# A change to a kernel

A Trainium2 kernel in raw Bass. Each change is traced through the code before it is run; then its result is given, and at the end why.

## The inputs

From the reference program:

~~~python
kernel_name = 'mk_prb_d2_jaxref_r8_2739e7'
~~~

The reference program's inputs, by name, type and shape:

~~~text
L0_attn_hidden_states: float32 [4, 512, 256]
L0_attn_w_qkv: float32 [768, 256]
L0_attn_b_qkv: float32 [768]
L0_attn_w_out: float32 [256, 256]
L0_attn_b_out: float32 [256]
L0_ffn_gate_weight: float32 [16, 256]
L0_ffn_w_gate: float32 [16, 256, 176]
L0_ffn_w_up: float32 [16, 256, 176]
L0_ffn_w_down: float32 [16, 176, 256]
L0_ffn_ws_gate: float32 [256, 352]
L0_ffn_ws_up: float32 [256, 352]
L0_ffn_ws_down: float32 [352, 256]
L1_attn_w_qkv: float32 [384, 256]
L1_attn_b_qkv: float32 [384]
L1_attn_w_out: float32 [256, 256]
L1_attn_b_out: float32 [256]
L1_ffn_W1: float32 [7, 256, 256]
L1_ffn_Wg: float32 [7, 256, 256]
L1_ffn_W2: float32 [7, 256, 256]
L1_ffn_Ws1: float32 [256, 256]
L1_ffn_Wsg: float32 [256, 256]
L1_ffn_Ws2: float32 [256, 256]
L1_ffn_gate_w: float32 [256, 7]
L1_ffn_gate_b: float32 [7]
L1_ffn_biases: float32 [7]
~~~

## The kernel

This version passes the check below. Parts that the changes do not touch are left out, as marked.

~~~python
import concourse.bass as bass
from concourse import mybir
from contextlib import ExitStack
P = 128
B, S, H = 4, 512, 256
T = B * S
TT = T // P
KH = H // P
QT = S // P
# ... lines 10 to 16 stand in the diff
NG, R, HD = 8, 4, 8
EPS = 1e-5
LN_COLS = 2 * (E0 + 1)
LN_COLS1 = 2 * (E1 + 1)
AW0 = KH * 3 * H + KH * H + KH * E0
AW1 = KH * (H + 2 * NG * HD) + KH * H + KH * (E1 + 1)
# ... lines 23 to 64 stand in the diff
        def carve(tensor):
            at = [0]
# ... lines 67 to 85 left out
        (w0_hi, w0_lo), _ = attention_weights(AW0, 3 * H, E0)
# ... lines 87 to 90 left out
        tr, tf = carve(work_r), carve(work_f)
# ... lines 92 to 98 left out
        tr, tf = carve(work_r), carve(work_f)
# ... lines 100 to 107 left out
        pt = [tf(R, S) for _ in range(2)]
        ot = tf(S)
# ... lines 110 to 128 stand in the diff
        s_dve, s_xb, s_ve, s_rt = sem("s_dve"), sem("s_xb"), sem("s_ve"), sem("s_rt")
        s_xn, s_xnT, s_xh, s_xl = sem("s_xn"), sem("s_xnT"), sem("s_xh"), sem("s_xl")
        s_lg, s_ex, s_exd = sem("s_lg"), sem("s_ex"), sem("s_exd")
        s_gw, s_gt, s_wt = sem("s_gw"), sem("s_gt"), sem("s_wt")
        s_lc, s_g0, s_g1 = sem("s_lc"), sem("s_g0"), sem("s_g1")
        a_pj, a_hi, a_lo, a_vt, a_vx = sem("a_pj"), sem("a_hi"), sem("a_lo"), sem("a_vt"), sem("a_vx")
        a_vh, a_vl, a_sc, a_m, a_n = sem("a_vh"), sem("a_vl"), sem("a_sc"), sem("a_m"), sem("a_n")
        a_e, a_r, a_p, a_pt, a_ph, a_pl = (sem(n) for n in ("a_e", "a_r", "a_p", "a_pt", "a_ph", "a_pl"))
        a_cx, a_ch, a_cl, a_o, a_y = (sem(n) for n in ("a_cx", "a_ch", "a_cl", "a_o", "a_y"))
# ... lines 138 to 143 stand in the diff
        b_km = sem("b_km")
        b_pv, b_ot, b_ox, b_rc, b_on, b_nt = (sem(n) for n in ("b_pv", "b_ot", "b_ox", "b_rc", "b_on", "b_nt"))
        b_nh, b_nl, b_o, b_y = (sem(n) for n in ("b_nh", "b_nl", "b_o", "b_y"))
        block = ctx.enter_context(nc.Block())
# ... lines 148 to 156 stand in the diff
            if s == NG + 1:
                return {"maxima": 1, "values": 4, "stack_k": 6, "stack_q": 9, "outputs": 14, "project": QT * R}
# ... lines 159 to 162 left out
        def _(sp):
            for b in range(B):
                sp.dma_start(x[:, b * QT:(b + 1) * QT, :],
                             x_in[b * S:(b + 1) * S, :].rearrange("(t p) h -> p t h", p=P)).then_inc(s_x[b], 16)
# ... lines 167 to 183 stand in the diff
        @block.gpsimd
        def _(pool):
            nc.gpsimd.memset(zero[:, 0:1], 0.0).then_inc(s_zero, 1)
            nc.gpsimd.memset(zero[:, 1:2], -0.5).then_inc(s_zero, 1)
            pool.wait_ge(s_zero, 2)
            def high(o, i):
                return nc.gpsimd.tensor_tensor(o, i, zero[:, 0:1].broadcast_to([P, i.shape[1]]), ALU.add)
# ... lines 191 to 196 left out
            def add_bias(layer):
                pool.wait_ge(s_xn, (layer + 1) * TT)
                nc.gpsimd.tensor_tensor(x[:], x[:], bo[layer].unsqueeze(1).broadcast_to([P, TT, H]),
                                        ALU.add).then_inc(s_xb, 1)
            def split_tile(layer, f, wh):
                fw_hi, fw_lo = fw[layer]
                high(fw_hi[:, f, :], raw[:, f * WS:(f + 1) * WS]).then_inc(s_wh, 1)
                pool.wait_ge(s_wh, wh)
                nc.gpsimd.tensor_tensor(fw_lo[:, f, :], raw[:, f * WS:f * WS + WT],
                                        fw_hi[:, f, 0:WT].bitcast(f32), ALU.subtract).then_inc(s_split, 1)
# ... lines 207 to 227 left out
            def key_copies(b, g):
                pool.wait_ge(b_ks, b * NG + (g + 1))
                for r in range(R):
# ... lines 231 to 255 stand in the diff
                nc.tensor.matmul(o, w_hi, x_hi, start=first, stop=False)
                nc.tensor.matmul(o, w_hi, x_lo, start=False, stop=False)
                return nc.tensor.matmul(o, w_lo, x_hi, start=False, stop=last)
            def tokens_t(layer, b):
                pe.wait_ge(s_xn, layer * TT + (b + 1) * QT)
# ... lines 261 to 265 left out
            def logits(layer, b, o):
                gate_hi, gate_lo = (w0_hi[2], w0_lo[2]) if layer == 0 else (w1_hi[2], w1_lo[2])
                tok = slice(b * S, (b + 1) * S)
# ... lines 269 to 278 left out
            def to_tokens(bank, y_hi, y_lo, w_hi, w_lo, first, last):
                for t in range(QT):
                    tok = slice(t * P, (t + 1) * P)
                    ins = mm3(psum[:, bank + t // 2, (t % 2) * H:(t % 2 + 1) * H], y_hi[:, tok], y_lo[:, tok],
                              w_hi, w_lo, first and t % 2 == 0, last and t % 2 == 1)
                return ins
            def gating_transposes(layer, cols):
                pe.wait_ge(s_gw, B + layer)
                for t in range(TT):
                    ins = nc.tensor.transpose(psum[:, 4 - layer + t // 4, (t % 4) * P:(t % 4 + 1) * P],
                                              gw[:, t * cols:t * cols + P].bitcast(f32), ident)
                ins.then_inc(s_gt, 1)
# ... lines 291 to 459 left out
            def stage(b, s, last):
# ... lines 461 to 463 left out
                for i in range(QT * R):
# ... lines 465 to 504 left out
                        stack_q(s + 1)
# ... lines 506 to 512 stand in the diff
                        logits(1, n, psum[:, 4 + n, :])
                if not front:
                    values(b, s - 1, QT - 2)
                    values(b, s - 1, QT - 1)
            def sequence(b, last):
# ... lines 518 to 524 stand in the diff
            tokens_t(1, 2)
            pe.wait_ge(s_split, SPLIT_A1)
# ... lines 527 to 539 left out
            pe.wait_ge(b_qs, 1)
            stage(0, 0, False)
# ... lines 542 to 554 stand in the diff
                                                  on[:, b * QT + t, k * P:(k + 1) * P], ident)
                    ins.then_inc(b_nt, 1)
            for b in range(B):
                tok = slice(b * S, (b + 1) * S)
                pe.wait_ge(b_nl, 2 * b + 2)
                for i in range(KH):
# ... lines 561 to 568 stand in the diff
                return nc.scalar.copy(o, i)
            def high_parts(layer, b):
                for k in range(KH):
                    act.wait_ge(s_xnT, layer * 2 * B + b * KH + k + 1)
                    copy(xt_hi[:, k, b * S:(b + 1) * S], psum[:, xt_bank(layer, b, k), :]).then_inc(s_xh, 1)
            def normalised(layer, b):
                act.wait_ge(s_nm, layer * B + b + 1)
                for t in range(b * QT, (b + 1) * QT):
                    nc.scalar.activation(xn[:, t, :], x[:, t, :], ACT.Identity, scale=rs[:, 4, t:t + 1],
                                         bias=rs[:, 7, t:t + 1]).then_inc(s_xn, 1)
# ... lines 579 to 581 left out
            def gating_exp(ne, count, n):
                act.wait_ge(s_ex, count)
                nc.scalar.activation(pr[:, 0:n, 0:ne], pr[:, 0:n, 0:ne], ACT.Exp).then_inc(s_exd, 1)
            def gating_weights(layer):
                act.wait_ge(s_gt, layer + 1)
                copy(wt[:, :].rearrange("p (a b) -> p a b", a=B), psum[:, 4 - layer:8 - layer, :]).then_inc(s_wt, 1)
# ... lines 588 to 665 left out
            def outputs(b, g):
# ... lines 667 to 669 left out
                copy(ot[:], psum[:, 7, :]).then_inc(b_ot, 1)
            def stage(b, s, last):
                back, stacks = s >= 1, not (last and s >= NG - 1)
# ... lines 673 to 681 stand in the diff
                            act.wait_ge(b_st, b * (2 * NG * QT) + ((g * QT + t) * 2 + h + 1))
                            if g * QT + t >= 2:
                                act.wait_ge(b_pv, b * (NG * QT) + (g * QT + t - 1))
                            nc.scalar.activation(pt[t % 2][:, 2 * h:2 * h + 2, :], psum[:, 3 + 2 * h:5 + 2 * h, :],
                                                 ACT.Exp, scale=float(HD) ** -0.5).then_inc(b_ex, 1)
# ... lines 687 to 715 left out
            logits(1, 1, psum[:, 5, :])
            stack_q(0, 1)
# ... lines 718 to 734 stand in the diff
            done = [0]
            def then(ins):
                done[0] += 1
                ins.then_inc(s_dve, 1)
                dve.wait_ge(s_dve, done[0])
# ... lines 740 to 748 left out
            def root(layer, b):
# ... lines 750 to 756 left out
                v.scalar_tensor_tensor(out=rs[:, 7, tiles], in0=mv[:, tiles, 0], scalar=-1.0, in1=rstd,
                                       op0=ALU.mult, op1=ALU.mult).then_inc(s_nm, 1)
            def low_parts(layer, b):
                for k in range(KH):
                    dve.wait_ge(s_xh, layer * 2 * B + b * KH + k + 1)
                    tok = slice(b * S, (b + 1) * S)
# ... lines 763 to 772 stand in the diff
                    v.tensor_copy(lg[:, :, 0:ne], logits).then_inc(s_lc, 1)
                else:
                    v.tensor_tensor(lg[:, :, 0:ne], logits, gate_b.unsqueeze(1).broadcast_to([P, TT, ne]),
                                    ALU.add).then_inc(s_lc, 1)
                dve.wait_ge(s_lc, layer + 1)
            def gating(layer, ne, top, count, tiles, n, chain, base):
                step = [0]
                assert layer == 1 or n == QT
                def then(ins):
                    step[0] += 1
                    ins.then_inc(chain, 1)
                    dve.wait_ge(chain, base + step[0])
# ... lines 785 to 790 left out
                def exponents():
                    if layer == 0:
                        then(v.tensor_copy(l, lg[:, tiles, 0:ne]))
                    then(v.reduce_max(sm5, l, AX.X))
                    v.tensor_tensor(p, l, col(sm5), ALU.subtract).then_inc(s_ex, 1)
# ... lines 796 to 824 left out
            def add_to_tokens(tiles, bank):
                return v.tensor_tensor(x[:, tiles, :], x[:, tiles, :],
                                       psum[:, bank:bank + 2, :].rearrange("p c (t h) -> p (c t) h", h=H), ALU.add)
# ... lines 828 to 939 left out
            def normalise(b, g):
# ... lines 941 to 944 left out
                v.tensor_tensor(on[:, bass.ts(b, QT), g * 32:(g + 1) * 32].rearrange("p t (r d) -> p t r d", d=HD),
                                o[:, :, 0:HD].rearrange("p (t r) d -> p t r d", r=R),
                                rec[:].rearrange("p (t r) -> p t r", r=R).unsqueeze(3).broadcast_to([P, QT, R, HD]),
# ... lines 948 to 965 stand in the diff
                    if s == NG + 1 and i == turn["values"] + 1:
# ... lines 967 to 987 left out
            v.memset(rec[:], 0.0).then_inc(b_on, 1)
# ... lines 989 to 998 stand in the diff
                stage(B - 1, s, True)
            normalise(B - 1, NG - 1)
            for n in range(2 * B):
                dve.wait_ge(b_nh, n + 1)
                b, k = n // KH, n % KH
                v.tensor_tensor(on_lo[:, k, b * S:(b + 1) * S], psum[:, n, :], on_hi[:, k, b * S:(b + 1) * S].bitcast(f32),
                                ALU.subtract).then_inc(b_nl, 1)
            dve.wait_ge(s_xb, 2)
# ... lines 1007 to 1013 stand in the diff
    from concourse.bass_utils import run_bass_kernel_spmd
    a = {k: np.ascontiguousarray(v) for k, v in inputs.items()}
    zeros = lambda *s: np.zeros(s, np.float32)
    def halves(w):
        return w.reshape(KH, P, -1).transpose(1, 0, 2).reshape(P, -1)
# ... lines 1019 to 1024 left out
    def ffn(gate, up, down, groups, nf, hidden_expert, experts):
        tiles = groups * nf
# ... lines 1027 to 1038 left out
    def wide(w):
        return w.transpose(1, 0, 2).reshape(H, -1)
    pad = G0 * NF0 * P - E0 * F0 - FS0
    ffn0 = ffn(np.concatenate([wide(a["L0_ffn_w_gate"]), a["L0_ffn_ws_gate"], zeros(H, pad)], 1),
# ... lines 1043 to 1052 stand in the diff
            for slot, part in enumerate((0, 0, 1)):
# ... lines 1054 to 1057 left out
                    selk[g * HD + d, part, g, 32 * r + slot * HD + d] = 1.0
    sel = np.concatenate([selq.reshape(P, -1), selk.reshape(P, -1)], 1)
# ... lines 1060 to 1067 stand in the diff
        const[:, P + 1 + E0 * E0 + e * E1:P + 1 + E0 * E0 + e * E1 + e] = 1.0
    bias = np.concatenate([columns(a["L0_attn_b_qkv"]), columns(a["L1_attn_b_qkv"]),
                           np.broadcast_to(a["L1_ffn_gate_b"], (P, E1)),
                           np.broadcast_to(a["L1_ffn_biases"], (P, E1)),
# ... lines 1072 to 1078 stand in the diff
        arrays[f"in_{name}"] = np.ascontiguousarray(value)
        args.append(nc.dram_tensor(f"in_{name}", value.shape, mybir.dt.float32, kind="ExternalInput").ap())
    args.append(nc.dram_tensor("out_0", (T, H), mybir.dt.float32, kind="ExternalOutput").ap())
# ... lines 1082 to 1084 left out
~~~

## The check

Each version is built for the chip and then run in the instruction-level simulator with its race detector on. The run must end, and the outputs must be finite and agree with the reference within bounds. A version can fail by a data race, a semaphore race, a deadlock, NaN or inf, wrong values, a read of memory that it has not written, or a refusal by the build. The simulator fills memory that was never written with NaN and refuses most reads of bytes that still belong to an earlier tile. The race detector takes semaphore waits and drains, with what follows from them, as order. Queue order serves between TensorE's matmuls and transposes, except in the row-tile case below; on another engine it does not order a compute instruction's write after an earlier compute instruction's read, whatever the distance. It also counts as data races, when nothing orders them, two engines on one PSUM bank and 32-partition quadrant, reads included; two matmuls from different row tiles of one tiling mode into one bank and quadrant; and two Pool instructions in which different Q7 cores both read or both write the same 16 partitions, the cores being counted from each operand's start partition. A wait on an engine's compute instruction covers its earlier compute instructions. Most reads of SBUF or PSUM bytes last written under another tensor's name are refused, padding included.

## Change 1, to the kernel above

~~~diff
--- before.py
+++ after.py
@@ -10,7 +10,11 @@
 E0, TOP0, F0, FS0 = 16, 4, 176, 352
 E1, TOP1, F1 = 7, 3, 256
 NF0, G0 = 5, 5
-NF1, G1 = 4, 4
+NFS1 = F1 // 128
+NB1 = T * TOP1 // P + E1 - 1
+WD = 2 * KH * P + H
+WE1 = KH * 2 * WD
+NCH1 = (E1 + 1) * KH
 WC = 2 * KH * P
 WT = WC + H
 WS = WT + P
@@ -23,42 +27,87 @@
 NSELQ = 2 * 4 * P
 NSELK = 2 * NG * P
 GATE_STEPS = 12
-CF = P + 1 + E0 * E0 + E1 * E1 + R
+CF0 = P + 1 + E0 * E0 + E1 * E1 + R
+NJ = T // P
+CF = CF0 + 2 * P + 16 + 80 + NJ
+SBUF0 = 16512
 BF = 6 + 3 + 2 * E1 + 2 * H
-def program(nc, x_in, aw0_in, aw1_in, sel_in, ffn0_in, ffn1_in, const_in, bias_in, out):
+def program(nc, x_in, aw0_in, aw1_in, sel_in, ffn0_in, moe1_in, const_in, bias_in, out):
     f32, f32r = mybir.dt.float32, mybir.dt.float32r
     ALU, ACT, AX = mybir.AluOpType, mybir.ActivationFunctionType, mybir.AxisListType
     ctx = ExitStack()
     with ctx:
-        def sb(name, shape, dt=f32):
-            return ctx.enter_context(nc.sbuf_tensor(name, shape, dt))
+        i32, u32 = mybir.dt.int32, mybir.dt.uint32
+        def place(name, col, shape, dt=f32):
+            return nc.alloc_sbuf_tensor_at(name, shape, dt, offset=SBUF0 + 4 * col)
         def sem(name):
             return ctx.enter_context(nc.semaphore(name))
-        x = sb("x", [P, TT, H])
-        xn = sb("xn", [P, TT, H])
-        xt_hi = sb("xt_hi", [P, KH, T], f32r)
-        xt_lo = sb("xt_lo", [P, KH, T], f32r)
-        wt = sb("wt", [P, T], f32r)
-        raw = sb("raw", [P, NF0 * WS])
-        awr = sb("awr", [P, max(2 * AW0, 2 * AW1 + NSELQ + NSELK)], f32r)
-        const = sb("const", [P, CF])
-        bias = sb("bias", [P, BF])
-        st = sb("st", [P, TT, 6])
-        mv = sb("mv", [P, TT, 2])
-        zero = sb("zero", [P, 2])
-        rs = sb("rs", [P, 8, TT])
-        lg = sb("lg", [P, TT, E0])
-        pr = sb("pr", [P, TT, E0])
-        rank = sb("rank", [P, TT, E0])
-        gw = sb("gw", [P, TT * LN_COLS + P], f32r)
-        work_r = sb("work_r", [P, 13824], f32r)
-        work_f = sb("work_f", [P, 7760])
+        XT, WT0, RAW, AWR = 4096, 12288, 14336, 18816
+        XN = AWR + 5664
+        WORK = XN + 4096
+        TAIL = WORK + 13824 + 7760
+        x = place("x", 0, [P, TT, H])
+        xt_hi = place("xt_hi", XT, [P, KH, T], f32r)
+        xt_lo = place("xt_lo", XT + 4096, [P, KH, T], f32r)
+        wt = place("wt", WT0, [P, T], f32r)
+        raw = place("raw", RAW, [P, NF0 * WS])
+        awr = place("awr", AWR, [P, 5664], f32r)
+        xn = place("xn", XN, [P, TT, H])
+        work_r = place("work_r", WORK, [P, 13824], f32r)
+        work_f = place("work_f", WORK + 13824, [P, 7760])
+        const = place("const", TAIL, [P, CF])
+        bias = place("bias", TAIL + 808, [P, BF])
+        st = place("st", TAIL + 1344, [P, TT, 6])
+        mv = place("mv", TAIL + 1440, [P, TT, 2])
+        zero = place("zero", TAIL + 1472, [P, 2])
+        rs = place("rs", TAIL + 1480, [P, 8, TT])
+        lg = place("lg", TAIL + 1608, [P, TT, E0])
+        pr = place("pr", TAIL + 1864, [P, TT, E0])
+        rank = place("rank", TAIL + 2120, [P, TT, E0])
+        gw = place("gw", TAIL + 2376, [P, TT * LN_COLS + P], f32r)
+        on = place("on", RAW, [P, TT, H])
+        slot = place("slot", TAIL + 2376, [P, TT * TOP1], i32)
+        wk = place("wk", TAIL + 2424, [P, TT * TOP1])
+        eid = place("eid", TAIL + 2472, [P, 64], i32)
+        r8 = place("r8", WT0, [P, TT, 8])
+        m8 = place("m8", WT0 + 128, [P, TT, 8])
+        i8 = place("i8", WT0 + 256, [P, TT, 8], u32)
+        fi = place("fi", WT0 + 384, [P, TT, TOP1])
+        oh = place("oh", WT0 + 432, [P, TT, TOP1, E1])
+        mask = place("mask", WT0 + 768, [P, TT, E1])
+        tmp = place("tmp", WT0 + 880, [P, TT, TOP1, E1])
+        scan = [place(f"scan{i}", WT0 + 1216 + 184 * i, [P, 25, E1]) for i in range(2)]
+        base = place("base", WT0 + 1584, [P, TT, E1])
+        small = place("small", WT0 + 1696, [P, 64])
+        cmpb = place("cmpb", WT0, [P, NB1 * E1])
+        stage1 = place("stage1", WT0, [P, 2, WD])
+        wexp = place("wexp", XN, [P, E1 * WE1], f32r)
+        wsh = place("wsh", AWR + 2 * AW1, [P, NFS1, 2, WD], f32r)
+        on_hi = place("on_hi", TAIL - 8192, [P, KH, T], f32r)
+        on_lo = place("on_lo", TAIL - 4096, [P, KH, T], f32r)
+        xb = place("xb", RAW, [P, 3, H])
+        xbh = place("xbh", RAW + 768, [P, 2, KH, P], f32r)
+        xbl = place("xbl", RAW + 1280, [P, 2, KH, P], f32r)
+        sgb = place("sgb", RAW + 1792, [P, 2, F1])
+        hb = place("hb", RAW + 2304, [P, 2, F1])
+        hbh = place("hbh", RAW + 2816, [P, 2, KH, P], f32r)
+        hbl = place("hbl", RAW + 3328, [P, 2, KH, P], f32r)
+        yb = place("yb", RAW + 3840, [P, 2, H])
+        yg = place("yg", XN, [P, TT * TOP1, H])
+        h1_hi = place("h1_hi", XN + 4 * WE1, [P, 4, S], f32r)
+        h1_lo = place("h1_lo", XN + 4 * WE1 + 2048, [P, 4, S], f32r)
+        sg1 = place("sg1", XN + 4 * WE1 + 4096, [P, 2, S])
+        hh1 = place("hh1", XN + 4 * WE1 + 5120, [P, 2, S])
         psum = ctx.enter_context(nc.psum_tensor("psum", [P, 8, 512], f32))
         ident = const[:, 0:P]
         kone = const[:, P:P + 1]
         low0 = const[:, P + 1:P + 1 + E0 * E0]
-        low1 = const[:, P + 1 + E0 * E0:CF - R]
-        head_rows = const[:, CF - R:CF]
+        low1 = const[:, P + 1 + E0 * E0:CF0 - R]
+        head_rows = const[:, CF0 - R:CF0]
+        before, ones = const[:, CF0:CF0 + P], const[:, CF0 + P:CF0 + 2 * P]
+        numbers = const[:, CF0 + 2 * P:CF0 + 2 * P + 16]
+        blocks = const[:, CF0 + 2 * P + 16:CF0 + 2 * P + 96]
+        fills = const[:, CF0 + 2 * P + 96:CF]
         bq0, bq1 = bias[:, 0:6], bias[:, 6:9]
         gate_b, route_b = bias[:, 9:9 + E1], bias[:, 9 + E1:9 + 2 * E1]
         bo = [bias[:, BF - (2 - i) * H:BF - (1 - i) * H] for i in range(2)]
@@ -110,19 +159,14 @@
         mx = tf(2, QT * R)
         rec = tf(QT * R)
         ks = tf(S)
-        tr = carve(work_r[:, 13824 - 2 * KH * T:13824])
-        on_hi, on_lo = tr(KH, T), tr(KH, T)
-        on = xn
         tf = carve(work_f)
-        fw = []
-        for nf in (NF0, NF1):
-            tiles = carve(work_r)(nf, WS + WT)
-            fw.append((tiles[:, :, 0:WS], tiles[:, :, WS:WS + WT]))
+        tiles = carve(work_r)(NF0, WS + WT)
+        fw = [(tiles[:, :, 0:WS], tiles[:, :, WS:WS + WT])]
         tr = carve(work_r[:, NF0 * (WS + WT):13824])
         h_hi, h_lo = tr(4, S), tr(4, S)
         sg, su, hh = tf(2, S), tf(2, S), tf(2, S)
         compared = [[work_f[:, a + i * n:a + (i + 1) * n] for i in range(2)]
-                    for a, n in ((KH * S + QT * S + 4 * QT, QT * E0 * E0), (6192, TT * E1 * E1))]
+                    for a, n in ((KH * S + QT * S + 4 * QT, QT * E0 * E0),)]
         s_x, s_c = [sem(f"s_xin{b}") for b in range(B)], sem("s_c")
         s_lt, s_lx, s_zero, s_nm = (sem(n) for n in ("s_lt", "s_lx", "s_zero", "s_nm"))
         s_raw, s_split, s_wh = sem("s_raw"), sem("s_split"), sem("s_wh")
@@ -138,6 +182,15 @@
         f_gu, f_s, f_p, f_h, f_hi, f_lo, f_dn, f_y = (
             [sem(f"{n}{i}") for i in range(2)] for n in ("f_gu", "f_s", "f_p", "f_h", "f_hi", "f_lo", "f_dn", "f_y"))
         s_out = sem("s_out")
+        m_mask, m_pre, m_tot, m_slot = sem("m_mask"), sem("m_pre"), sem("m_tot"), sem("m_slot")
+        m_init, m_scat = sem("m_init"), sem("m_scat")
+        m_raw, m_own, m_whi, m_wlo = [sem(f"m_raw{i}") for i in range(2)], sem("m_own"), sem("m_whi"), sem("m_wlo")
+        m_xb, m_st = [sem(f"m_xb{i}") for i in range(3)], [sem(f"m_st{i}") for i in range(2)]
+        m_tx, m_xh, m_xl, m_u, m_sg, m_h = (sem(n) for n in ("m_tx", "m_xh", "m_xl", "m_u", "m_sg", "m_h"))
+        m_th, m_hh, m_hl, m_d, m_y = (sem(n) for n in ("m_th", "m_hh", "m_hl", "m_d", "m_y"))
+        m_gat, m_fin = [sem(f"m_gat{b}") for b in range(B)], sem("m_fin")
+        xg = nc.dram_tensor("xg", (NB1 * P, H), f32, kind="Internal").ap()
+        yg_out = nc.dram_tensor("yg_out", (NB1 * P, H), f32, kind="Internal").ap()
         b_pj, b_kv, b_hi, b_lo, b_vt, b_va = (sem(n) for n in ("b_pj", "b_kv", "b_hi", "b_lo", "b_vt", "b_va"))
         b_sq, b_qs, b_sk, b_ks, b_sn, b_mx = (sem(n) for n in ("b_sq", "b_qs", "b_sk", "b_ks", "b_sn", "b_mx"))
         b_m1, b_m2, b_mt, b_qm, b_st, b_ex = (sem(n) for n in ("b_m1", "b_m2", "b_mt", "b_qm", "b_st", "b_ex"))
@@ -148,9 +201,10 @@
         SPLIT_A0 = 1
         SPLIT_F0 = SPLIT_A0
         SPLIT_A1 = SPLIT_F0 + G0 * NF0 + 1
-        SPLIT_F1 = SPLIT_A1
         def xt_bank(layer, b, k):
             return 2 * k + b if layer == 1 and b < 2 else 2 * b + k
+        def routes(b, s):
+            return isinstance(b, int) and b == 0 and s == NG
         def turns(s, following):
             if following and s == NG - 1:
                 return {"maxima": 1, "project": 4, "stack_k": 7, "stack_q": 10, "outputs": 14}
@@ -167,17 +221,45 @@
             sp.dma_start(const[:], const_in).then_inc(s_c, 16)
             sp.dma_start(bias[:], bias_in).then_inc(s_c, 16)
             sp.dma_start(raw[:, 0:AW0], aw0_in).then_inc(s_raw, 16)
+            sp.wait_ge(s_split, SPLIT_A0)
+            for r in range(0, NB1 * P, T):
+                n = min(T, NB1 * P - r)
+                sp.dma_start(xg[r:r + n, :], x_in[0:n, :]).then_inc(m_init, 16)
             with sp.Fori(0, G0) as g:
                 sp.wait_ge(s_split, g * NF0 + SPLIT_F0)
                 sp.dma_start(raw[:], ffn0_in[bass.ts(g, P), :]).then_inc(s_raw, 16)
             sp.wait_ge(s_split, SPLIT_F0 + G0 * NF0)
             sp.dma_start(raw[:, 0:AW1], aw1_in).then_inc(s_raw, 16)
             sp.dma_start(raw[:, AW1:AW1 + NSELQ + NSELK], sel_in).then_inc(s_raw, 16)
-            with sp.Fori(0, G1) as g:
-                sp.wait_ge(s_split, g * NF1 + SPLIT_F1)
-                sp.dma_start(raw[:, 0:NF1 * WS], ffn1_in[bass.ts(g, P), :]).then_inc(s_raw, 16)
+            def load_weights(n):
+                if n < 2:
+                    sp.wait_ge(m_slot, 1)
+                else:
+                    sp.wait_ge(m_wlo, n - 1)
+                sp.dma_start(stage1[:, n % 2, :], moe1_in[n * P:(n + 1) * P, :]).then_inc(m_raw[n % 2], 16)
+            def load_block(i):
+                if i == 0:
+                    sp.wait_ge(m_scat, 16 * TT * TOP1)
+                    sp.wait_ge(b_nt, 2 * B)
+                if i >= 3:
+                    sp.wait_ge(m_tx, i - 2)
+                sp.dma_start(xb[:, i % 3, :], xg[i * P:(i + 1) * P, :]).then_inc(m_xb[i % 3], 16)
+            for n in range(6):
+                load_weights(n)
+            for i in range(3):
+                load_block(i)
+            for n in range(6, 9):
+                load_weights(n)
+            for i in range(NB1 + 2):
+                if i + 3 < NB1:
+                    load_block(i + 3)
+                if i + 9 < NCH1:
+                    load_weights(i + 9)
+                if i >= 2:
+                    sp.wait_ge(m_y, i - 1)
+                    sp.dma_start(yg_out[(i - 2) * P:(i - 1) * P, :], yb[:, i % 2, :]).then_inc(m_st[i % 2], 16)
             for b in range(B):
-                sp.wait_ge(f_y[1], (G1 - 1) * B + b + 2)
+                sp.wait_ge(m_fin, b + 1)
                 sp.dma_start(out[b * S:(b + 1) * S, :].rearrange("(t p) h -> p t h", p=P),
                              x[:, b * QT:(b + 1) * QT, :]).then_inc(s_out, 16)
             sp.wait_ge(s_out, 16 * B)
@@ -231,25 +313,45 @@
                     ins = nc.gpsimd.tensor_tensor(km[g % 4][:, r, :], ks, head_rows[:, r:r + 1].broadcast_to([P, S]),
                                                   ALU.mult)
                 ins.then_inc(b_km, 1)
-            for g in range(NG):
-                key_copies(0, g)
-                if g == 1:
-                    add_bias(1)
-            with pool.Fori(1, B) as b:
+            def scatter(t, k):
+                nc.gpsimd.indirect_dma_start(xg, bass.IndirectOffsetOnAxis(ap=slot[:, t * TOP1 + k:t * TOP1 + k + 1], axis=0),
+                                             xn[:, t, :], None).then_inc(m_scat, 16)
+            def gather(t, k):
+                nc.gpsimd.indirect_dma_start(yg[:, t * TOP1 + k, :], None, yg_out,
+                                             bass.IndirectOffsetOnAxis(ap=slot[:, t * TOP1 + k:t * TOP1 + k + 1], axis=0)
+                                             ).then_inc(m_gat[t // QT], 16)
+            def chunk(n):
+                if n < E1 * KH:
+                    w = wexp[:, n * 2 * WD:(n + 1) * 2 * WD]
+                    return w[:, 0:WD], w[:, WD:2 * WD]
+                return wsh[:, n - E1 * KH, 0, :], wsh[:, n - E1 * KH, 1, :]
+            for b in range(B):
                 for g in range(NG):
                     key_copies(b, g)
-            pool.wait_ge(s_raw, (G0 + 4) * 16)
-            pool.wait_ge(b_st, 2 * B * NG * QT)
-            pool.wait_ge(s_gw, B + 1)
-            for f in range(NF1):
-                if (f + 1) * (WS + WT) > 13824 - 2 * KH * T:
-                    pool.wait_ge(b_o, B)
-                split_tile(1, f, 2 + G0 * NF0 + f + 1)
-            for g in range(1, G1):
-                pool.wait_ge(s_raw, g * 16 + (G0 + 4) * 16)
-                for f in range(NF1):
-                    pool.wait_ge(f_dn[1], g * (B * NF1) + (f + 1 - NF1))
-                    split_tile(1, f, g * NF1 + (2 + G0 * NF0 + f + 1))
+                    if b == 0 and g == 1:
+                        add_bias(1)
+                    u = b * NG + g - 12
+                    if u == 0:
+                        pool.wait_ge(m_slot, 1)
+                        pool.wait_ge(m_init, 16 * -(-NB1 * P // T))
+                    if 0 <= u < TT:
+                        for k in range(TOP1):
+                            scatter(u, k)
+            pool.wait_ge(m_scat, 16 * TT * TOP1)
+            for n in range(NCH1):
+                w_hi, w_lo = chunk(n)
+                if n < 2:
+                    pool.wait_ge(m_raw[n], 16)
+                    high(w_hi, stage1[:, n, :]).then_inc(m_own, 1)
+                    pool.wait_ge(m_own, n + 1)
+                else:
+                    pool.wait_ge(m_whi, n - 1)
+                nc.gpsimd.tensor_tensor(w_lo, stage1[:, n % 2, :], w_hi.bitcast(f32), ALU.subtract).then_inc(m_wlo, 1)
+            for i in range(2):
+                pool.wait_ge(m_st[i], 16 * (NB1 // 2))
+            for t in range(TT):
+                for k in range(TOP1):
+                    gather(t, k)
         @block.tensor
         def _(pe):
             def mm3(o, w_hi, w_lo, x_hi, x_lo, first, last):
@@ -506,7 +608,15 @@
                     if i == turn["outputs"] and s >= 2:
                         if stacks:
                             pe.wait_ge(b_qs, b * NG + (s + 2))
+                        if routes(b, s):
+                            pe.wait_ge(m_tot, 1)
                         outputs_t(b, s - 2)
+                    if routes(b, s) and i == 12:
+                        pe.wait_ge(b_qs, b * NG + (s + 2))
+                        pe.wait_ge(m_mask, 1)
+                        m = mask[:].rearrange("p t e -> p (t e)")
+                        nc.tensor.matmul(psum[:, 0, 0:TT * E1], before, m, start=True, stop=True)
+                        nc.tensor.matmul(psum[:, 0, 256:256 + TT * E1], ones, m, start=True, stop=True).then_inc(m_pre, 1)
                     if s == 0 and i in (3, 6, 9, 12):
                         n = (3, 6, 9, 12).index(i)
                         pe.wait_ge(s_xl, 2 * B + (6 if n < 2 else 8))
@@ -518,7 +628,6 @@
                 for s in range(2, NG + (1 if last else 2)):
                     stage(b, s, last)
                 if last:
-                    gating_transposes(1, LN_COLS1)
                     pe.wait_ge(b_on, b * NG + NG)
                     outputs_t(b, NG - 1)
             tokens_t(1, 1)
@@ -542,13 +651,12 @@
             logits_by_token(1)
             pe.wait_ge(s_lc, 2)
             stage(0, 1, False)
-            with pe.Fori(0, B - 1) as b:
+            sequence(0, False)
+            with pe.Fori(1, B - 1) as b:
                 sequence(b, False)
             sequence(B - 1, True)
             pe.wait_ge(b_on, B * NG + 1)
             for b in range(B):
-                if b == 1:
-                    pe.wait_ge(s_wt, 2)
                 for k in range(KH):
                     for t in range(QT):
                         ins = nc.tensor.transpose(psum[:, 2 * b + k, t * P:(t + 1) * P],
@@ -561,8 +669,92 @@
                     ins = to_tokens(2 * b, on_hi[:, i, tok], on_lo[:, i, tok], w1_hi[1][:, i, :], w1_lo[1][:, i, :],
                                     i == 0, i == KH - 1)
                 ins.then_inc(b_o, 1)
-            pe.wait_ge(b_y, 2)
-            feed_forward(1, NF1, G1, SPLIT_F1, lambda: pe.wait_ge(b_y, B))
+            def block_t(i):
+                pe.wait_ge(m_xb[i % 3], 16 * (i // 3 + 1))
+                if i < 2:
+                    pe.wait_ge(b_y, 2)
+                else:
+                    pe.wait_ge(m_xl, i - 1)
+                for c in range(KH):
+                    ins = nc.tensor.transpose(psum[:, 2 + i % 2, c * P:(c + 1) * P], xb[:, i % 3, c * P:(c + 1) * P], ident)
+                ins.then_inc(m_tx, 1)
+            def block_up(i, off):
+                if i < E1:
+                    pe.wait_ge(m_wlo, KH * (i + 1))
+                pe.wait_ge(m_xl, i + 1)
+                if i >= 2:
+                    pe.wait_ge(m_h, i - 1)
+                for c in range(KH):
+                    hi, lo = (wexp[:, bass.ds(off + (c * 2 + q) * WD, 2 * F1)] for q in range(2))
+                    nc.tensor.matmul(psum[:, i % 2, :], xbh[:, i % 2, c, :], hi, start=c == 0, stop=False)
+                    nc.tensor.matmul(psum[:, i % 2, :], xbh[:, i % 2, c, :], lo, start=False, stop=False)
+                    ins = nc.tensor.matmul(psum[:, i % 2, :], xbl[:, i % 2, c, :], hi, start=False, stop=c == KH - 1)
+                ins.then_inc(m_u, 1)
+            def hidden_t(i):
+                pe.wait_ge(m_h, i + 1)
+                if i < 2:
+                    pe.wait_ge(b_y, 3)
+                else:
+                    pe.wait_ge(m_hl, i - 1)
+                for c in range(KH):
+                    ins = nc.tensor.transpose(psum[:, 4 + i % 2, c * P:(c + 1) * P], hb[:, i % 2, c * P:(c + 1) * P], ident)
+                ins.then_inc(m_th, 1)
+            def block_down(i, off):
+                pe.wait_ge(m_hl, i + 1)
+                if i < 2:
+                    pe.wait_ge(b_y, B)
+                else:
+                    pe.wait_ge(m_y, i - 1)
+                for c in range(KH):
+                    hi, lo = (wexp[:, bass.ds(off + ((c * 2 + q) * WD + 2 * F1), H)] for q in range(2))
+                    o = psum[:, 6 + i % 2, 0:H]
+                    nc.tensor.matmul(o, hbh[:, i % 2, c, :], hi, start=c == 0, stop=False)
+                    nc.tensor.matmul(o, hbh[:, i % 2, c, :], lo, start=False, stop=False)
+                    ins = nc.tensor.matmul(o, hbl[:, i % 2, c, :], hi, start=False, stop=c == KH - 1)
+                ins.then_inc(m_d, 1)
+            offs = {}
+            block_t(0)
+            block_t(1)
+            for i in range(NB1 + 2):
+                if i < NB1:
+                    offs[i] = pe.value_load(eid[0:1, i:i + 1], min_val=0, max_val=(E1 - 1) * WE1)
+                    block_up(i, offs[i])
+                if 0 <= i - 1 < NB1:
+                    hidden_t(i - 1)
+                if i + 2 < NB1:
+                    block_t(i + 2)
+                if i >= 2:
+                    block_down(i - 2, offs[i - 2])
+            def shared_up(j):
+                k, f = j // NFS1, j % NFS1
+                if j == 0:
+                    pe.wait_ge(m_wlo, NCH1)
+                    pe.wait_ge(m_h, NB1)
+                    pe.wait_ge(m_xl, NB1)
+                if j >= 2:
+                    pe.wait_ge(f_h[1], j - 1)
+                tok = slice(k * S, (k + 1) * S)
+                for c in range(2):
+                    for i in range(KH):
+                        col = slice((c * KH + i) * P, (c * KH + i + 1) * P)
+                        ins = mm3(psum[:, 2 * c + j % 2, :], wsh[:, f, 0, col], wsh[:, f, 1, col],
+                                  xt_hi[:, i, tok], xt_lo[:, i, tok], i == 0, i == KH - 1)
+                ins.then_inc(f_gu[1], 1)
+            def shared_down(j):
+                k, f = j // NFS1, j % NFS1
+                pe.wait_ge(f_lo[1], j + 1)
+                if j == 0:
+                    pe.wait_ge(m_y, NB1)
+                elif f == 0:
+                    pe.wait_ge(f_y[1], k)
+                to_tokens(6, h1_hi[:, j % 4, :], h1_lo[:, j % 4, :], wsh[:, f, 0, WC:WT], wsh[:, f, 1, WC:WT],
+                          f == 0, f == NFS1 - 1).then_inc(f_dn[1], 1)
+            shared_up(0)
+            shared_up(1)
+            for j in range(B * NFS1):
+                if j + 2 < B * NFS1:
+                    shared_up(j + 2)
+                shared_down(j)
         @block.scalar
         def _(act):
             def copy(o, i):
@@ -673,9 +865,9 @@
                 following = not last and s >= 1
                 if s >= 2:
                     outputs(b, s - 2)
-                if last and s == NG:
-                    gating_exp(E1, B + 1, TT)
                 for t in range(QT):
+                    if isinstance(b, int) and (b, s, t) == (0, 2, 1):
+                        gating_exp(E1, B + 1, TT)
                     if back:
                         g = s - 1
                         for h in range(2):
@@ -718,17 +910,68 @@
             for b in range(2, B):
                 logits(1, b, psum[:, 4 + b, :])
             stage(0, 1, False)
-            with act.Fori(0, B - 1) as b:
+            for s in range(2, NG + 2):
+                stage(0, s, False)
+            with act.Fori(1, B - 1) as b:
                 for s in range(2, NG + 2):
                     stage(b, s, False)
             for s in range(2, NG + 1):
                 stage(B - 1, s, True)
-            gating_weights(1)
+            def weights_high(n):
+                act.wait_ge(m_raw[n % 2], 16 * (n // 2 + 1))
+                if n >= 11:
+                    act.wait_ge(b_o, B)
+                if n < E1 * KH:
+                    o = wexp[:, n * 2 * WD:n * 2 * WD + WD]
+                else:
+                    o = wsh[:, n - E1 * KH, 0, :]
+                copy(o, stage1[:, n % 2, :]).then_inc(m_whi, 1)
             for n in range(2 * B):
                 act.wait_ge(b_nt, n + 1)
                 b, k = n // KH, n % KH
                 copy(on_hi[:, k, b * S:(b + 1) * S], psum[:, n, :]).then_inc(b_nh, 1)
-            feed_forward(1, NF1, G1)
+            for n in range(2, 6):
+                weights_high(n)
+            def block_high(i):
+                act.wait_ge(m_tx, i + 1)
+                if i >= 2:
+                    act.wait_ge(m_u, i - 1)
+                copy(xbh[:, i % 2].rearrange("p c t -> p (c t)"), psum[:, 2 + i % 2, 0:H]).then_inc(m_xh, 1)
+            def block_silu(i):
+                act.wait_ge(m_u, i + 1)
+                if i >= 2:
+                    act.wait_ge(m_h, i - 1)
+                nc.scalar.activation(sgb[:, i % 2, :], psum[:, i % 2, 0:F1], ACT.Silu).then_inc(m_sg, 1)
+            def hidden_high(i):
+                act.wait_ge(m_th, i + 1)
+                if i >= 2:
+                    act.wait_ge(m_d, i - 1)
+                copy(hbh[:, i % 2].rearrange("p c t -> p (c t)"), psum[:, 4 + i % 2, 0:F1]).then_inc(m_hh, 1)
+            def block_out(i):
+                act.wait_ge(m_d, i + 1)
+                if i >= 2:
+                    act.wait_ge(m_st[i % 2], 16 * (i // 2))
+                copy(yb[:, i % 2, :], psum[:, 6 + i % 2, 0:H]).then_inc(m_y, 1)
+            block_high(0)
+            block_high(1)
+            for n in range(6, 9):
+                weights_high(n)
+            for i in range(NB1 + 2):
+                if i + 9 < NCH1:
+                    weights_high(i + 9)
+                if i < NB1:
+                    block_silu(i)
+                if 0 <= i - 1 < NB1:
+                    hidden_high(i - 1)
+                if i + 2 < NB1:
+                    block_high(i + 2)
+                if i >= 2:
+                    block_out(i - 2)
+            for j in range(B * NFS1):
+                act.wait_ge(f_gu[1], j + 1)
+                nc.scalar.activation(sg1[:, j % 2, :], psum[:, j % 2, :], ACT.Silu).then_inc(f_s[1], 1)
+                act.wait_ge(f_h[1], j + 1)
+                copy(h1_hi[:, j % 4, :], hh1[:, j % 2, :]).then_inc(f_hi[1], 1)
         @block.vector
         def _(dve):
             v = nc.vector
@@ -763,10 +1006,11 @@
                     v.tensor_tensor(xt_lo[:, k, tok], psum[:, xt_bank(layer, b, k), :], xt_hi[:, k, tok].bitcast(f32),
                                     ALU.subtract).then_inc(s_xl, 1)
             def take_logits(layer, ne):
-                ne1 = ne + 1
-                then(v.memset(gw[:].bitcast(mybir.dt.uint32), 0))
-                then(v.memset(gw[:, 0:TT * 2 * ne1].rearrange("p (t c) -> p t c", c=2 * ne1)[:, :, ne:ne1].bitcast(f32),
-                              1.0))
+                if layer == 0:
+                    ne1 = ne + 1
+                    then(v.memset(gw[:].bitcast(mybir.dt.uint32), 0))
+                    then(v.memset(gw[:, 0:TT * 2 * ne1].rearrange("p (t c) -> p t c", c=2 * ne1)[:, :, ne:ne1].bitcast(f32),
+                                  1.0))
                 dve.wait_ge(s_lx, layer + 1)
                 logits = psum[:, 4:8, :].rearrange("p b (t e) -> p (b t) e", e=P)[:, :, 0:ne]
                 if layer == 0:
@@ -948,18 +1192,19 @@
                                 ALU.mult).then_inc(b_on, 1)
             def stage(b, s, last):
                 front, following = not (last and s == NG), not last and s >= 1
-                if not front:
-                    exponents, comparisons, weights = gating(1, E1, TOP1, B + 1, slice(0, TT), TT, s_g1, 0)
-                    exponents()
                 turn = turns(s, following)
+                first = isinstance(b, int) and b == 0
                 for i in range(QT * R):
+                    if first and 3 <= s < NG:
+                        next(to_mask, None)
+                    if routes(b, s) and i == 13:
+                        place_totals()
+                    if first and s > NG:
+                        next(to_slots, None)
                     if i == turn["maxima"] + 1 and s >= 1:
                         dve.wait_ge(b_mt, b * NG + s)
                         v.tensor_tensor(qm[(s - 1) % 2], psum[:, 0, :], qs[(s - 1) % 2].bitcast(f32),
                                         ALU.add).then_inc(b_qm, 1)
-                        if not front:
-                            comparisons()
-                            weights()
                     if front:
                         dve.wait_ge(b_sn, b * NP + (s * QT * R + i + 1))
                         v.reduce_max(mx[:, s % 2, i:i + 1], psum[:, 1 + i % 2, :], AX.X).then_inc(b_mx, 1)
@@ -989,10 +1234,132 @@
             values_by_key(0, psum[:, 3, :])
             low_parts(1, B - 2)
             low_parts(1, B - 1)
+            def note(ins):
+                done[0] += 1
+                ins.then_inc(s_dve, 1)
+            def noted():
+                dve.wait_ge(s_dve, done[0])
+            pe1, mx1, sm1 = pr[:, :, 0:E1], rs[:, 5, :], rs[:, 6, :]
+            per_token = lambda c: c.unsqueeze(2).broadcast_to([P, TT, E1])
+            cnt, nblk, first_block = scan[0][:, 24, :], small[:, 0:E1], small[:, 16:16 + E1]
+            def exponents1():
+                then(v.reduce_max(mx1, lg[:, :, 0:E1], AX.X))
+                v.tensor_tensor(pe1, lg[:, :, 0:E1], per_token(mx1), ALU.subtract).then_inc(s_ex, 1)
+            def mask_steps():
+                note(v.memset(r8[:], -3.0e38))
+                yield
+                dve.wait_ge(s_exd, B + 1)
+                note(v.reduce_sum(sm1, pe1, AX.X))
+                yield
+                noted()
+                note(v.reciprocal(mx1, sm1))
+                yield
+                noted()
+                note(v.tensor_tensor(pe1, pe1, per_token(mx1), ALU.mult))
+                yield
+                noted()
+                note(v.tensor_tensor(r8[:, :, 0:E1], pe1, route_b.unsqueeze(1).broadcast_to([P, TT, E1]), ALU.add))
+                yield
+                noted()
+                for t in range(TT):
+                    note(v.max(m8[:, t, :], r8[:, t, :]))
+                    yield
+                    noted()
+                    note(v.max_index(i8[:, t, :], m8[:, t, :], r8[:, t, :]))
+                    yield
+                noted()
+                note(v.tensor_copy(fi[:], i8[:, :, 0:TOP1]))
+                yield
+                noted()
+                note(v.tensor_tensor(oh[:].rearrange("p t k e -> p (t k) e"),
+                                     fi[:].rearrange("p t k -> p (t k)").unsqueeze(2).broadcast_to([P, TT * TOP1, E1]),
+                                     numbers[:, 0:E1].unsqueeze(1).broadcast_to([P, TT * TOP1, E1]), ALU.is_equal))
+                yield
+                noted()
+                v.reduce_sum(mask[:], oh[:].rearrange("p t k e -> p t e k"), AX.X).then_inc(m_mask, 1)
+                yield
+            def slot_steps():
+                yield
+                noted()
+                for n, d in enumerate((1, 2, 4, 8)):
+                    a, c = scan[n % 2], scan[(n + 1) % 2]
+                    note(v.tensor_tensor(c[:, 8:25, :], a[:, 8:25, :], a[:, 8 - d:25 - d, :], ALU.add))
+                    yield
+                    noted()
+                cb = tmp[:].rearrange("p t k e -> p (t k e)")[:, 0:E1 * NJ].rearrange("p (e j) -> p e j", j=NJ)
+                note(v.tensor_tensor(cb, cnt.unsqueeze(2).broadcast_to([P, E1, NJ]),
+                                     fills.unsqueeze(1).broadcast_to([P, E1, NJ]), ALU.is_gt))
+                yield
+                noted()
+                note(v.reduce_sum(nblk, cb, AX.X))
+                yield
+                noted()
+                ce = cb.rearrange("p e j -> p (e j)")[:, 0:E1 * E1].rearrange("p (a b) -> p a b", b=E1)
+                note(v.tensor_tensor(ce, low1.rearrange("p (a b) -> p a b", b=E1),
+                                     nblk.unsqueeze(1).broadcast_to([P, E1, E1]), ALU.mult))
+                yield
+                noted()
+                note(v.reduce_sum(first_block, ce, AX.X))
+                yield
+                noted()
+                note(v.tensor_tensor(base[:], base[:], scan[0][:, 8:24, :], ALU.add))
+                yield
+                noted()
+                note(v.scalar_tensor_tensor(out=base[:], in0=first_block.unsqueeze(1).broadcast_to([P, TT, E1]),
+                                            scalar=float(P), in1=base[:], op0=ALU.mult, op1=ALU.add))
+                yield
+                noted()
+                note(v.tensor_tensor(tmp[:], oh[:], base[:].unsqueeze(2).broadcast_to([P, TT, TOP1, E1]), ALU.mult))
+                yield
+                noted()
+                note(v.reduce_sum(fi[:], tmp[:], AX.X))
+                yield
+                noted()
+                note(v.tensor_copy(slot[:], fi[:].rearrange("p t k -> p (t k)")))
+                yield
+                note(v.tensor_tensor(tmp[:], oh[:], pe1.unsqueeze(2).broadcast_to([P, TT, TOP1, E1]), ALU.mult))
+                yield
+                noted()
+                weight = wk[:].rearrange("p (t k) -> p t k", k=TOP1)
+                note(v.reduce_sum(weight, tmp[:], AX.X))
+                yield
+                noted()
+                note(v.reduce_sum(mx1, weight, AX.X))
+                yield
+                noted()
+                note(v.reciprocal(sm1, mx1))
+                yield
+                noted()
+                note(v.tensor_tensor(weight, weight, sm1.unsqueeze(2).broadcast_to([P, TT, TOP1]), ALU.mult))
+                yield
+                at = cmpb[0:1, :].rearrange("p (b e) -> p b e", e=E1)
+                noted()
+                note(v.tensor_tensor(at, blocks[0:1, 0:NB1].unsqueeze(2).broadcast_to([1, NB1, E1]),
+                                     first_block[0:1].unsqueeze(1).broadcast_to([1, NB1, E1]), ALU.is_ge))
+                yield
+                noted()
+                note(v.reduce_sum(small[0:1, 0:NB1], at, AX.X))
+                yield
+                noted()
+                v.tensor_scalar(eid[0:1, 0:NB1], small[0:1, 0:NB1], -1.0, float(WE1), ALU.add, ALU.mult).then_inc(m_slot, 1)
+                yield
+            def place_totals():
+                note(v.memset(scan[0][:], 0.0))
+                note(v.memset(scan[1][:], 0.0))
+                noted()
+                dve.wait_ge(m_pre, 1)
+                note(v.tensor_copy(scan[0][:, 9:25, :], psum[:, 0, 256:256 + TT * E1].rearrange("p (t e) -> p t e", e=E1)))
+                v.tensor_copy(base[:], psum[:, 0, 0:TT * E1].rearrange("p (t e) -> p t e", e=E1)).then_inc(m_tot, 1)
+                dve.wait_ge(m_tot, 1)
+            to_mask, to_slots = mask_steps(), slot_steps()
             stage(0, 0, False)
             take_logits(1, E1)
-            stage(0, 1, False)
-            with dve.Fori(0, B - 1) as b:
+            exponents1()
+            for s in range(1, NG + 2):
+                stage(0, s, False)
+            for _ in to_slots:
+                pass
+            with dve.Fori(1, B - 1) as b:
                 for s in range(2, NG + 2):
                     stage(b, s, False)
             for s in range(2, NG + 1):
@@ -1007,7 +1374,56 @@
             for b in range(B):
                 dve.wait_ge(b_o, b + 1)
                 add_to_tokens(slice(b * QT, (b + 1) * QT), 2 * b).then_inc(b_y, 1)
-            feed_forward(1, NF1, G1)
+            def block_low(i):
+                dve.wait_ge(m_xh, i + 1)
+                v.tensor_tensor(xbl[:, i % 2].rearrange("p c t -> p (c t)"), psum[:, 2 + i % 2, 0:H],
+                                xbh[:, i % 2].rearrange("p c t -> p (c t)").bitcast(f32), ALU.subtract).then_inc(m_xl, 1)
+            def block_hidden(i):
+                dve.wait_ge(m_sg, i + 1)
+                if i >= 2:
+                    dve.wait_ge(m_th, i - 1)
+                v.tensor_tensor(hb[:, i % 2, :], sgb[:, i % 2, :], psum[:, i % 2, F1:2 * F1], ALU.mult).then_inc(m_h, 1)
+            def hidden_low(i):
+                dve.wait_ge(m_hh, i + 1)
+                v.tensor_tensor(hbl[:, i % 2].rearrange("p c t -> p (c t)"), psum[:, 4 + i % 2, 0:F1],
+                                hbh[:, i % 2].rearrange("p c t -> p (c t)").bitcast(f32), ALU.subtract).then_inc(m_hl, 1)
+            block_low(0)
+            block_low(1)
+            for i in range(NB1 + 1):
+                if i < NB1:
+                    block_hidden(i)
+                if i >= 1:
+                    hidden_low(i - 1)
+                if i + 2 < NB1:
+                    block_low(i + 2)
+            def add_shared(k):
+                dve.wait_ge(f_dn[1], (k + 1) * NFS1)
+                add_to_tokens(slice(k * QT, (k + 1) * QT), 6).then_inc(f_y[1], 1)
+            def combine(b):
+                dve.wait_ge(m_gat[b], 16 * QT * TOP1)
+                dve.wait_ge(f_y[1], b + 1)
+                for k in range(TOP1):
+                    if k:
+                        noted()
+                    for t in range(b * QT, (b + 1) * QT):
+                        n = t * TOP1 + k
+                        ins = v.scalar_tensor_tensor(out=x[:, t, :], in0=yg[:, n, :], scalar=wk[:, n:n + 1], in1=x[:, t, :],
+                                                     op0=ALU.mult, op1=ALU.add)
+                        if k < TOP1 - 1:
+                            note(ins)
+                ins.then_inc(m_fin, 1)
+            dve.wait_ge(b_y, B)
+            for j in range(B * NFS1):
+                dve.wait_ge(f_s[1], j + 1)
+                v.tensor_tensor(hh1[:, j % 2, :], sg1[:, j % 2, :], psum[:, 2 + j % 2, :], ALU.mult).then_inc(f_h[1], 1)
+                if j % NFS1 == 0 and j:
+                    add_shared(j // NFS1 - 1)
+                dve.wait_ge(f_hi[1], j + 1)
+                v.tensor_tensor(h1_lo[:, j % 4, :], hh1[:, j % 2, :], h1_hi[:, j % 4, :].bitcast(f32),
+                                ALU.subtract).then_inc(f_lo[1], 1)
+            add_shared(B - 1)
+            for b in range(B):
+                combine(b)
 def kernel(**inputs):
     import numpy as np
     import concourse.bacc as bacc
@@ -1043,10 +1459,10 @@
                np.concatenate([wide(a["L0_ffn_w_up"]), a["L0_ffn_ws_up"], zeros(H, pad)], 1),
                np.concatenate([a["L0_ffn_w_down"].reshape(-1, H), a["L0_ffn_ws_down"], zeros(pad, H)], 0),
                G0, NF0, lambda i: min(i // F0, E0), E0)
-    ffn1 = ffn(np.concatenate([wide(a["L1_ffn_W1"]), a["L1_ffn_Ws1"]], 1),
-               np.concatenate([wide(a["L1_ffn_Wg"]), a["L1_ffn_Wsg"]], 1),
-               np.concatenate([a["L1_ffn_W2"].reshape(-1, H), a["L1_ffn_Ws2"]], 0),
-               G1, NF1, lambda i: i // F1, E1)
+    experts1 = np.concatenate([a["L1_ffn_W1"], a["L1_ffn_Wg"], a["L1_ffn_W2"]], 2).reshape(E1 * KH * P, WD)
+    shared1 = np.concatenate([np.concatenate([halves(a["L1_ffn_Ws1"][:, f:f + P]), halves(a["L1_ffn_Wsg"][:, f:f + P]),
+                                              a["L1_ffn_Ws2"][f:f + P]], 1) for f in range(0, F1, P)], 0)
+    moe1 = np.concatenate([experts1, shared1], 0)
     selq, selk = zeros(P, 2, 4, P), zeros(P, 2, NG, P)
     for r in range(R):
         for d in range(HD):
@@ -1060,8 +1476,14 @@
     const = zeros(P, CF)
     const[:, 0:P] = np.eye(P, dtype=np.float32)
     for r in range(R):
-        const[32 * r:32 * r + 32, CF - R + r] = 1.0
+        const[32 * r:32 * r + 32, CF0 - R + r] = 1.0
         const[32 * r + 3 * HD:32 * r + 3 * HD + 2, P] = 1.0
+    const[:, CF0:CF0 + P] = np.triu(np.ones((P, P), np.float32), 1)
+    const[:, CF0 + P:CF0 + 2 * P] = 1.0
+    const[:, CF0 + 2 * P:CF0 + 2 * P + 16] = np.arange(16)
+    const[:, CF0 + 2 * P + 16:CF0 + 2 * P + 96] = np.arange(80)
+    const[:, CF0 + 2 * P + 96:CF] = np.arange(NJ) * P
+    const[:, CF0 + 2 * P + 96] = -1.0
     for e in range(E0):
         const[:, P + 1 + e * E0:P + 1 + e * E0 + e] = 1.0
     for e in range(E1):
@@ -1072,7 +1494,7 @@
                            np.broadcast_to(a["L0_attn_b_out"], (P, H)),
                            np.broadcast_to(a["L1_attn_b_out"], (P, H))], 1)
     host = {"x": a["L0_attn_hidden_states"].reshape(T, H), "aw0": aw0, "aw1": aw1, "sel": sel,
-            "ffn0": ffn0, "ffn1": ffn1, "const": const, "bias": bias}
+            "ffn0": ffn0, "moe1": moe1, "const": const, "bias": bias}
     nc = bacc.Bacc("TRN2", target_bir_lowering=False, num_devices=1)
     arrays, args = {}, []
     for name, value in host.items():
~~~

### Trace

1. Hunks in order.
   - Constants: NB1 = 2048*3/128+6 = 54, WD = 768, WE1 = 3072, NCH1 = 16; CF grows to 806.
   - All SBUF tensors move to fixed columns with overlays (`on`, `xb`, `hb` on RAW; `r8`, `oh`, `scan`, `stage1` on WT0; `wexp`, `yg`, `h1_hi` on XN; `slot`, `wk`, `eid` on gw).
   - New m_* semaphores; DRAM `xg`, `yg_out`.
   - SP: init of `xg`, weight and block loads, `yg_out` stores.
   - Pool: scatters, low halves of weights, gathers.
   - PE: routing matmuls in bank 0, expert blocks on banks 0-7, shared FFN on banks 0-3, 6, 7.
   - ACT: high halves, Silu, copies.
   - DVE: `mask_steps`, `slot_steps`, `place_totals`, block work, `combine`.
   - Host: `moe1`, new constants.

2. Space, in columns, then in bytes. RAW 14336+4480 = 18816 = AWR; +5664 = 24480 = XN; +4096 = 28576 = WORK; +21584 = 50160 = TAIL. `gw` ends at TAIL+2376+16*34+128 = 53208 columns, so 212832 B. With SBUF0 = 16512 the end is 229344, against 224 KiB = 229376 active bytes per partition, as the Trainium skill gives it. It fits by 32 B. `bias` ends at 808+535 = 1343, below `st` at 1344.

3. Does `wexp` overwrite live data? Chunk n starts at XN+1536n. Chunks 0 and 1 lie on `xn`; Pool writes them after `pool.wait_ge(m_scat, 16 * TT * TOP1)`. Chunk 2 also touches `xn`, but its load waits `m_wlo` 1, which follows that Pool wait. Chunk 11 spans 41376..42912 and meets `on_hi` at 41968; `if n >= 11: act.wait_ge(b_o, B)` covers it. Chunk 10 ends at 41376, clear of `on_hi`.

4. Could a block read an expert whose weights have not arrived? `const[:, CF0 + 2 * P + 96] = -1.0` makes the first comparison true even at count 0, so each expert has at least one block and block i's expert is at most i. For i=0 the wait is m_wlo 2, for i=6 it is 14. The block total is at most 54, and unused slots hold rows from `m_init` (4 DMAs for 6912 rows; Pool waits 64).

5. Bank 0 in routing: PE at stage 8, i=12 waits `b_qs` and `m_mask`, then writes columns 0..111 and 256..367. Both matmuls start fresh; the second clears bits only, not data, so the first's result stays. DVE at i=13 waits `m_pre`, copies both and raises `m_tot`; PE waits `m_tot` before `outputs_t`. The mask generator has 40 yields: 5 before the tiles, 32 for the 16 tiles, 3 after. Stages 3 to 7 offer 80 trips, so `m_mask` is raised before stage 8. The default turn table is left out, so the exact trip of `outputs` is unseen here.

6. Now `slot_steps`, resumed by `if first and s > NG: next(to_slots, None)` in stage 9 and drained by `for _ in to_slots: pass`. The scan first: shifts 1, 2, 4, 8 over rows 8..24 with rows 0..7 zeroed in both buffers end in `scan[0]`; row 24 is the full count and rows 8..23 are exclusive prefixes. Correct.

7. The next statement is `cb = tmp[:].rearrange("p t k e -> p (t k) e")[:, 0:E1 * NJ].rearrange("p (e j) -> p e j", j=NJ)`. `tmp` is `[P, TT, TOP1, E1]` = [128, 16, 3, 7]. Is the first result two-dimensional with 336 elements per partition? The pattern groups only t and k, so it is [128, 48, 7], three dimensions. The slice then asks 0:112 of a dimension of 48. Whether it is refused or clamped, the result still has three dimensions.

8. The second pattern, `"p (e j) -> p e j"`, names two input dimensions on a three-dimensional access pattern. If the bounds are clamped, 48 with j=16 would give e=3, not 7, and the trailing 7 has no name. No reading yields the [128, 7, 16] that the following `tensor_tensor` needs with `cnt.unsqueeze(2).broadcast_to([P, E1, NJ])`. The later `cb.rearrange("p e j -> p (e j)")[:, 0:E1 * E1]` confirms that a flat view was intended. The statement is ordinary Python run while the kernel is traced, on every build, since the generator is always drained. It stops the build.

9. Remaining places. `load_block(0)` waits `b_nt` 2B, so `xb` does not hit `on` under PE's transposes; `load_block(3)` waits `m_tx` 1. `block_high(2)` waits `m_u` 1 before reusing `xbh` slot 0. `eid` reaches PE through m_slot, Pool, m_scat, SP and m_xb. `cmpb` takes 378 columns, short of `fi` at 384.

10. The tail: `yg` ends at XN+12288, exactly where `h1_hi` begins. Gathers wait both `m_st` at 16*27, so every block store has landed. `hh1` lies on experts 5 and 6; DVE waits `f_s`, and ACT raised it after `block_out(53)` waited `m_d` 54. `combine` waits 16*12 on its own `m_gat[b]` and then `f_y`. No order fault found in these lines.

11. Weighing: the synchronisation traced holds, but `cb` in `slot_steps` applies a two-name pattern to a three-dimensional view, after a slice of 112 out of 48. It does not depend on a schedule and is met while the instruction stream is being constructed, before any simulation. The forecast is that the build stops with a shape or rearrange error.

Verdict before the run: the build refuses it (chance of passing: 4 in 100).

### Result

The version passed the check. It also gave the right result on a Trainium2 chip.

## Why change 1 passed

A near version deadlocked:

~~~text
DeadlockException: Deadlock detected!
simulate(): machine quiescent with 11 timeline(s) still parked — deadlock:
  Core 0: ACT waits for PE, PE waits for SP, SP waits for ACT.
  The program has branches, so an instruction said to be still to come may never run.
  Core 0: ACT is stuck at I-11700 (EventSemaphore, just before kernel.py:761): m_tx (Sem183) is 3 and must be >= 4. PE I-5820 (Matmult, kernel.py:679) would add 1, but comes 2 instructions after I-5818, where PE is stuck; 50 more instructions would add to it.
[cut]
~~~

From that version to this one:

~~~diff
--- before.py
+++ after.py
@@ -252,4 +252,6 @@
                 load_weights(n)
             for i in range(NB1 + 2):
+                if i + 3 < NB1:
+                    load_block(i + 3)
                 if i + 9 < NCH1:
                     load_weights(i + 9)
@@ -257,6 +259,4 @@
                     sp.wait_ge(m_y, i - 1)
                     sp.dma_start(yg_out[(i - 2) * P:(i - 1) * P, :], yb[:, i % 2, :]).then_inc(m_st[i % 2], 16)
-                if 3 <= i + 1 < NB1:
-                    load_block(i + 1)
             for b in range(B):
                 sp.wait_ge(m_fin, b + 1)
@@ -1477,5 +1477,5 @@
     const[:, 0:P] = np.eye(P, dtype=np.float32)
     for r in range(R):
-        const[32 * r:32 * r + 32, CF - R + r] = 1.0
+        const[32 * r:32 * r + 32, CF0 - R + r] = 1.0
         const[32 * r + 3 * HD:32 * r + 3 * HD + 2, P] = 1.0
     const[:, CF0:CF0 + P] = np.triu(np.ones((P, P), np.float32), 1)
~~~

Progress of the three-slot `xb` ring is the easiest thing to break. The rule comes from the code and the deadlock message: a load must not wait behind an event that itself needs that load.

The near version ran `load_block(i + 1)` last in SP's trip. Block 3 therefore came at i=2, behind `sp.wait_ge(m_y, i - 1)` with value 1. ACT raises that in `block_out(0)`, after `block_high(3)` at i=1, which needs `m_tx` 4. PE raises that in `block_t(3)`, which needs block 3. The message names this ring: "ACT waits for PE, PE waits for SP, SP waits for ACT", with `m_tx` at 3. The other two waits are not printed, but the code fixes them: with `m_tx` at 3 PE is in `block_t(3)`, whose only wait on SP is `m_xb[0]`, and `m_y` is the only semaphore raised by ACT that SP's printed code waits for.

Here `load_block(i + 3)` opens the trip. Block 3 is issued at i=0, and its own wait is only `m_tx` 1 from `block_t(0)`. The wait for `m_y` 1 at i=2 follows the issue of blocks 3, 4 and 5. `block_out(0)` follows `block_high(4)`, and block 4 was issued at i=1. In general, trip i's `m_y` wait needs blocks up to i+2, issued by trip i-1. `sp.wait_ge(m_tx, i - 2)` still protects each reused slot.

The second hunk, `CF` to `CF0`, mends another fault: the near version left the `head_rows` columns of the host constant at zero. It touches no wait and has no part in the deadlock.

The trace in hindsight. Step 7 went wrong by misquoting. The printed statement flattens fully: `tmp[:].rearrange("p t k e -> p (t k e)")[:, 0:E1 * NJ]`. The form `"p t k e -> p (t k) e"` belongs to the `oh` comparison in `mask_steps`. With the real pattern the view is [128, 336], the slice is [128, 112], and `"p (e j) -> p e j"` gives [128, 7, 16], as the next operand needs. Steps 8 and 11 fall with it; copying the line again would have shown this.

Step 9 checked `load_block(3)` only for overwriting. No step asked whether PE and ACT can reach `m_y` 1 before SP issues the blocks they need, the place where the near version hung. The printed loops of the three engines settle that.

Step 10 also misplaces `hh1`: it spans XN+17408 to XN+18432, wholly inside expert 5 (XN+15360 to XN+18432). The ordering given there still covers it.

To carry over. When loads and stores share one issuing queue, run the first trips on all engines and check that every load needed to reach a wait is issued before it. Before forecasting a shape refusal, recopy the rearrange pattern from the line itself.
